# A change to a kernel

A Trainium2 kernel in raw Bass. Each change is traced through the code before it is run; then its result is given, and at the end why.

## The inputs

The reference program's inputs, by name, type and shape:

~~~text
x: float32 [16, 128, 256]
ctx_1024: float32 [16, 128, 256]
g_xattn: float32 [1]
g_ffn: float32 [1]
L0_xattn_ln_g: float32 [256]
L0_xattn_ln_b: float32 [256]
L0_xattn_cln_g: float32 [256]
L0_xattn_cln_b: float32 [256]
L0_xattn_Wq: float32 [256, 1024]
L0_xattn_Wkv: float32 [256, 128]
L0_xattn_Wo: float32 [1024, 256]
L0_xattn_Wff1: float32 [256, 2048]
L0_xattn_Wff2: float32 [1024, 256]
L0_ffn_gate_w: float32 [8, 256]
L0_ffn_up_w: float32 [8, 256, 256]
L0_ffn_up_b: float32 [8, 256]
L0_ffn_down_w: float32 [8, 256, 256]
L0_ffn_down_b: float32 [8, 256]
L0_ffn_sh_up_w: float32 [256, 256]
L0_ffn_sh_up_b: float32 [256]
L0_ffn_sh_down_w: float32 [256, 256]
L0_ffn_sh_down_b: float32 [256]
~~~

## The kernel

This version passes the check below. Parts that the changes do not touch are left out, as marked.

~~~python
from contextlib import ExitStack
import numpy as np
import concourse.bass as bass
from concourse import mybir
F32 = mybir.dt.float32
F32R = mybir.dt.float32r
I32 = mybir.dt.int32
ALU = mybir.AluOpType
ACT = mybir.ActivationFunctionType
AX = mybir.AxisListType
P = 128
NB, D = 16, 256
H, DH = 16, 64
FF = 1024
NE, HID = 8, 256
KT = D // P
NG = NB // 2
GT = 2 * P
NU = 8
NFF = FF // P
EPS = 1e-5
NEWTON = 3
LN_STEPS = 9 + 3 * NEWTON
# ... lines 24 to 44 left out
CHUNKS_A = ["wkv", "wq0", "wq1", "ff1_0", "ff2_0", "wo_0", "ff1_1", "ff1_2", "ff2_1", "wo_1", "ff1_3"]
# ... lines 46 to 49 left out
NCA = len(CHUNKS_A)
NPOS = NE + 1
# ... lines 52 to 54 left out
NTS = NB - 2
NCH = 2 * NTS
TILES = NCH + NE - 1
WINDOW = 4
NWIN = (TILES + 1) // WINDOW
SHIFT = 3
assert (TILES - 3) % WINDOW == 0
# ... lines 62 to 74 stand in the diff
    with stack:
        def sb(name, shape, dt=F32):
            return stack.enter_context(nc.sbuf_tensor(name, shape, dt))
        def sem(name):
            return stack.enter_context(nc.semaphore(name))
# ... lines 80 to 89 left out
        stage = sb("stage", [P, 2, 1024])
        ident = sb("ident", [P, P])
# ... lines 92 to 96 left out
        gates = sb("gates", [P, 2])
        xs = sb("xs", [P, NB, D])
        ct = sb("ct", [P, 2, D])
# ... lines 100 to 106 stand in the diff
        q_t = sb("q_t", [P, 2, H // 2, GT], F32R)
        q = [q_t[:, 0], q_t[:, 1]]
        kz = [sb("kz_h", [P, 2, 2, P], F32R), sb("kz_l", [P, 2, 2, P], F32R)]
# ... lines 110 to 128 left out
        g1 = sb("g1", [P, NB])
        g2 = sb("g2", [P, NB])
        g3 = sb("g3", [P, NB])
        lg, ga = [t.rearrange("p (t e) -> p t e", t=NB) for t in (th[:, 0:P], th[:, P:2 * P])]
        gb, oh1 = [t.rearrange("p (t e) -> p t e", t=NB) for t in (u1[:, 0:P], u1[:, P:2 * P])]
        comb = uf[:, 0:NPOS * NB].rearrange("p (c t) -> p c t", c=NPOS)
        shared = weights[:, 0:2048].rearrange("p (m k n) -> p m k n", m=4, k=KT)
        experts = weights[:, 4096:]
        lo_hot = weights[:, 2048:2048 + WAVE * P].rearrange("p (n c) -> p n c", n=WAVE)
# ... lines 138 to 144 stand in the diff
        token = consts[:, 168:168 + NTS]
        slot_token = consts[:, 192:192 + TILES].bitcast(I32)
        token_slot = consts[:, 240:240 + NCH].bitcast(I32)
        window = consts[0:1, 272:272 + NWIN].bitcast(I32)
        rank = spare[:, 0:NTS * NE].rearrange("p (t e) -> p t e", e=NE)
        slots8 = spare[:, 128:128 + NCH * NE].rearrange("p (t e) -> p t e", e=NE)
# ... lines 151 to 162 stand in the diff
        norm_rows = nc.dram_tensor("norm_rows", (NTS * P, D), F32).ap()
        slot_rows = nc.dram_tensor("slot_rows", (TILES * P, D), F32).ap()
        bias_rows = nc.dram_tensor("bias_rows", (2, 2 * NE + 1, D), F32).ap()
        bank = [stack.enter_context(nc.psum_tensor(f"bank{i}", [P, 512], F32)) for i in range(8)]
        sc_ps, t_ps, pv_ps, out_ps, mix_ps = bank[0:2], bank[2], bank[3], bank[4], bank[5:8]
        up_ps, dn_ps = bank[0:4], bank[4:8]
# ... lines 169 to 171 left out
        x_in = [sem(f"x_in{g}") for g in range(NG)]
# ... lines 173 to 176 left out
        chunk_split_done = [sem(f"chunk_split_done{n}") for n in range(NCA)]
        ring_hi_done = sem("ring_hi_done")
# ... lines 179 to 191 left out
        x1norm_done = sem("x1norm_done")
# ... lines 193 to 209 left out
        wo_done = sem("wo_done")
# ... lines 211 to 218 left out
        shifted_done = sem("shifted_done")
        gexp_done = sem("gexp_done")
        bias_done = sem("bias_done")
# ... lines 222 to 227 stand in the diff
        sort_consts = sem("sort_consts")
        chosen_done = sem("chosen_done")
# ... lines 230 to 235 stand in the diff
        xg_ready = sem("xg_ready")
        tile_up_filled = sem("tile_up_filled")
# ... lines 238 to 243 left out
        y_stored = [sem(f"y_stored{i}") for i in range(4)]
# ... lines 245 to 247 left out
        silu_done = sem("silu_done")
        hh_done = sem("hh_done")
        h_ready = sem("h_ready")
        dn_filled = sem("dn_filled")
        dn_freed = sem("dn_freed")
        written = sem("written")
        block = stack.enter_context(nc.Block())
        def buffer(n):
            if n < NCA:
                i = n % NSTAGE
                return (stage[:, i, :] if i < 2 else spare[:, (i - 2) * 1024:(i - 1) * 1024]), i
            i = (n - NCA) % 4
            return (stage[:, i, :] if i < 2 else pr.rearrange("p s h n -> p (s h n)") if i == 2
                    else spare[:, 1024:2048]), i
# ... lines 262 to 275 left out
        def chunk_split(n):
            c, (src, _) = CHUNKS_A[n], buffer(n)
            i = int(c[-1])
            if c.startswith("wq"):
                return src, wq[0][:, i, :], wq[1][:, i, :]
            if c.startswith("ff1"):
                w = [t.rearrange("p k (h n) -> p (k h) n", h=2)[:, :, 256 * i:256 * i + 256] for t in wf1]
# ... lines 283 to 288 stand in the diff
                c = n - NCA
                s = s.rearrange("p (m k n) -> p m k n", m=2, k=KT)
                pair = (sh_up_w, sh_down_w) if c == 0 else (up_w[c - 1], down_w[c - 1])
                return [(s[:, m], w.rearrange("(k p) n -> p k n", p=P)) for m, w in enumerate(pair)]
# ... lines 293 to 298 left out
            if name.startswith("ff1"):
                src = Wff1.rearrange("(k p) (h n) -> p k h n", p=P, h=2)[:, :, :, 256 * i:256 * i + 256]
                dst = s.rearrange("p (k h n) -> p k h n", k=KT, h=2)
# ... lines 302 to 306 left out
        def landed(eng, n):
            eng.wait_ge(stage_full[buffer(n)[1]], stage_value(n))
        def split(eng, n):
            eng.wait_ge(chunk_split_done[n] if n < NCA else ring_ready, 1 if n < NCA else n - NCA + 1)
# ... lines 311 to 313 left out
        def _(sp):
# ... lines 315 to 317 left out
            def load_ctx(g):
                if g > 0:
                    sp.wait_ge(cnorm_done, g)
                sp.dma_start(ct[:, :, :], ctx_in[2 * g:2 * g + 2].rearrange("b p d -> p b d")
                             ).then_inc(ctx_loaded, 16)
            def load_chunk(n):
                buf = buffer(n)[1]
                before = [m for m in range(n) if buffer(m)[1] == buf]
                if before:
                    split(sp, before[-1])
                for dst, src in chunk_loads(n):
                    sp.dma_start(dst, src).then_inc(stage_full[buf], 16)
# ... lines 330 to 337 left out
            sp.wait_ge(bias_split, 2)
            for a in range(2):
                for at, r in ((0, slice(5, 5 + NE)), (NE, slice(33, 33 + NE)), (2 * NE, slice(32, 33))):
                    sp.dma_start(bias_rows[a, at:at + r.stop - r.start],
                                 xmT[a][r, 0, (NB - 2) * P:NB * P].bitcast(F32)).then_inc(bias_stored, 16)
            load_ctx(2)
            load_chunk(NCA)
            load_chunk(NCA + 1)
            for g in range(NG - 1):
                sp.wait_ge(x1norm_done, g + 1)
                sp.dma_start(norm_rows[g * GT:(g + 1) * GT].rearrange("(b p) d -> p b d", p=P), xn[:, 0:2, :]
# ... lines 349 to 363 stand in the diff
                sp.dma_start(slot_rows[t * P:(t + 1) * P], ys[:, t % 4, :]).then_inc(y_stored[t % 4], 16)
            for s in range(STEPS):
                sp.wait_ge(back_added, 2 * min(TPS * (s + 1), NTS))
                if s == STEPS - 1:
                    sp.wait_ge(dn_freed, USE_DENSE + NE)
                sp.dma_start(out[TPS * s:TPS * (s + 1)].rearrange("b p d -> p b d"), xs[:, TPS * s:TPS * (s + 1), :]
                             ).then_inc(written, 16)
            sp.wait_ge(written, 16 * STEPS)
        @block.gpsimd
        def _(pool):
            pool.memset(ident[:, :], 0.0).then_inc(ident_done, 1)
# ... lines 375 to 378 left out
            pool.dma_start(dbrow[1:NPOS, :], down_b).then_inc(dbrow_in, 16)
# ... lines 380 to 382 left out
            def split_lo(n):
                src, hi, lo = chunk_split(n)
                pool.wait_ge(chunk_hi_done, n)
                pool.tensor_tensor(lo, src, hi.bitcast(F32), ALU.subtract).then_inc(chunk_split_done[n], 1)
            def transposed_lo(dst, count, ready):
                pool.wait_ge(tfh_done, count)
                pool.tensor_tensor(dst[1][:, :, :], tf[:, :, :], dst[0][:, :, :].bitcast(F32), ALU.subtract
                                   ).then_inc(ready, 1)
            def iteration(g, first=False, last=False):
                for s in range(NU):
                    u = g * NU + s
                    pool.wait_ge(rden_done, u + 1)
                    pool.tensor_tensor(pr[:, s % 2], pr[:, s % 2],
                                       rden[:, s % 2, :].unsqueeze(2).broadcast_to((P, 4, P)),
                                       ALU.mult).then_inc(probs_ready, 1)
# ... lines 398 to 413 left out
            iteration(NG - 1, last=True)
            pool.wait_ge(xnT_ready, NG)
            pool.iota(iota_lo, [[1, P]], base=0, channel_multiplier=0, allow_small_or_imprecise_dtypes=True)
            pool.iota(iota_tile, [[1, 40]], base=0, channel_multiplier=0, allow_small_or_imprecise_dtypes=True)
# ... lines 418 to 434 stand in the diff
            pool.wait_ge(ff2_done, NG * NU)
            pool.wait_ge(wo_done, NG * NU)
            pool.memset(ones.bitcast(F32), 1.0)
            pool.memset(brow.bitcast(F32), 0.0).then_inc(brow_zeroed, 1)
            pool.memset(before.bitcast(F32), 1.0).then_inc(sort_consts, 1)
            pool.wait_ge(sort_consts, 2)
            pool.affine_select(out=before, in_=before.bitcast(F32), compare_op=ALU.is_gt, fill=0.0,
                               base=0, pattern=[[1, P]], channel_multiplier=-1).then_inc(sort_consts, 1)
# ... lines 443 to 449 stand in the diff
                pool.indirect_dma_start(rows_g[:, t % 4, :], None, norm_rows[:, :],
                                        bass.IndirectOffsetOnAxis(ap=slot_token[:, t:t + 1], axis=0)
                                        ).then_inc(gathered[t % 4], 16)
            pool.wait_ge(gT_filled, TILES)
            for i in range(4):
                pool.wait_ge(y_stored[i], 16 * len(range(i, TILES, 4)))
# ... lines 456 to 463 left out
        def _(act):
# ... lines 465 to 473 left out
            def transposed_hi(name, g, first, last, dst):
                act.wait_ge(mix_freed, mix_index(name, g, first, last) + 1)
                act.activation(dst[:, :, :], tf[:, :, :], ACT.Copy).then_inc(tfh_done, 1)
            def keys_values_hi(g, first, last):
# ... lines 478 to 486 left out
                act.activation(vv[0][:, :, :], halves(b, 2)[:, :, 0:P], ACT.Copy).then_inc(vh_done, 1)
            def queries_hi(pair, g, first, last):
                b = mix_ps[mix_bank(f"QP{pair}", g, first, last)]
                act.wait_ge(mix_filled, mix_index(f"QP{pair}", g, first, last) + 1)
                act.activation(q[0][:, 2 * pair:2 * pair + 2, :], halves(b, 2), ACT.Copy).then_inc(qh_done, 1)
            def attended_hi(u, very_first):
                act.wait_ge(pv_filled, u + 1)
                if not very_first:
                    act.wait_ge(wo_done, u)
# ... lines 496 to 500 left out
            def probs_hi(u, very_first):
# ... lines 502 to 504 left out
                act.activation(pT[0][:, :], t_ps[:, :], ACT.Copy).then_inc(pTh_done, 1)
            def iteration(g, first=False, last=False):
                for s in range(NU + 2):
# ... lines 508 to 510 left out
                    if 1 <= s <= NU:
# ... lines 512 to 514 left out
                        act.activation(uT[0][:, (s - 1) % 2, :], uf[:, :], ACT.Copy).then_inc(uh_done, 1)
# ... lines 516 to 532 left out
                    if s < NU:
# ... lines 534 to 537 left out
                        act.activation(th[:, :], b[:, GT:2 * GT], ACT.Tanh, scale=0.5).then_inc(tanh_done, 1)
# ... lines 539 to 546 left out
            def split_hi(n):
                src, hi, _ = chunk_split(n)
                landed(act, n)
                act.activation(hi, src, ACT.Copy).then_inc(chunk_hi_done, 1)
# ... lines 551 to 562 left out
            def up_bias(pos):
                act.activation(bias[:, :, :], cols[:, :, bass.ds(pos + 4, 1)], ACT.Copy).then_inc(bias_done, 1)
            def hidden_hi(step, parity, pos, n):
                act.wait_ge(bias_done, pos + 1)
                for m in range(KT):
# ... lines 568 to 570 left out
                    act.activation(hf[:, m, 0:n], up_ps[2 * parity + m][:, 0:n], ACT.Silu,
                                   bias=bias[:, m, :]).then_inc(silu_done, 1)
                    act.wait_ge(silu_done, step * KT + (m + 1))
                    if m == 0:
                        if isinstance(step, int):
                            if step >= 2:
                                act.wait_ge(dn_filled, USE_DOWN[step - 2] + 2 if step < 6 else USE_DENSE + step - 5)
                        else:
                            act.wait_ge(dn_filled, step + (USE_DENSE - 5))
                    act.activation(hh[:, parity, 0, m, 0:n], hf[:, m, 0:n], ACT.Copy).then_inc(hh_done, 1)
            act.wait_ge(cols_done, 1)
            up_bias(0)
# ... lines 583 to 591 stand in the diff
                    if not (isinstance(t, int) and t < 1):
                        act.wait_ge(tile_up_filled, t)
                    act.activation(xg[0][:, (c + 1) % 2], halves(bank[(c + 1) % 2], 4)[:, 0:2, :], ACT.Copy
                                   ).then_inc(xgh_done, 1)
                if runs(t):
                    act.wait_ge(tile_up_filled, t + 1)
# ... lines 598 to 603 stand in the diff
                        act.wait_ge(tile_down_filled, t - 2)
# ... lines 605 to 616 stand in the diff
            with act.Fori(0, NE // 2 - 1) as i:
                for j in range(2):
                    up_bias(i * 2 + (3 + j))
                    hidden_hi(i * 2 + (STEPS + 2 + j), j, i * 2 + (3 + j), GT)
        @block.vector
        def _(dve):
            def norm_step(call, k, lo, hi, g_ctx, g_x, g_x1, after):
                c = slice(lo, hi)
                if k == 0:
                    if after:
                        dve.wait_ge(*after)
                else:
                    dve.wait_ge(ln_step, ln_base(call) + k)
                if k < 3:
                    tiles = [None if g_ctx is None else [ct[:, i, :] for i in range(2)],
                             None if g_x is None else x_tiles(g_x), None if g_x1 is None else x_tiles(g_x1)][k]
                    if tiles:
                        for i, t in enumerate(tiles):
                            done = dve.bn_stats(bn[:, 2 * k + i, :], t)
                    else:
                        done = dve.memset(rt[:, c], 0.0)
                elif k == 3:
                    dve.tensor_tensor(mean[:, c], bn[:, c, 1], bn[:, c, 4], ALU.add)
                    dve.tensor_tensor(rt[:, c], bn[:, c, 1], bn[:, c, 4], ALU.subtract)
                    done = dve.tensor_tensor(var[:, c], bn[:, c, 2], bn[:, c, 5], ALU.add)
                elif k == 4:
                    done = dve.tensor_tensor(rt[:, c], rt[:, c], rt[:, c], ALU.mult)
                elif k == 5:
                    done = dve.scalar_tensor_tensor(var[:, c], rt[:, c], D / 4.0, var[:, c], ALU.mult, ALU.add)
                elif k == 6:
                    dve.tensor_scalar(mean[:, c], mean[:, c], 0.5, None, ALU.mult)
                    for at, a, b in ((slice(0, 2), 1.0, EPS), (slice(2, 4), 1.0 + EPS, EPS * EPS), (slice(4, 6), 1.0, EPS)):
                        if lo <= at.start < hi:
                            done = dve.tensor_scalar(var[:, at], var[:, at], a / D, b, ALU.mult, ALU.add)
                elif k == 7:
                    done = dve.tensor_scalar(rt[:, c].bitcast(I32), var[:, c].bitcast(I32), 1, None,
                                             ALU.logical_shift_right)
                elif k == 8:
                    done = dve.tensor_scalar(ry[:, c].bitcast(I32), rt[:, c].bitcast(I32), -1.0, float(RSQRT_GUESS),
                                             ALU.mult, ALU.add)
                elif k % 3 == 0:
                    done = dve.tensor_tensor(rt[:, c], ry[:, c], ry[:, c], ALU.mult)
                elif k % 3 == 1:
                    done = dve.scalar_tensor_tensor(rt[:, c], rt[:, c], -0.5, var[:, c], ALU.mult, ALU.mult)
                else:
                    done = dve.scalar_tensor_tensor(ry[:, c], rt[:, c], 1.5, ry[:, c], ALU.add, ALU.mult)
                done.then_inc(ln_step, 1)
            def norm_apply(call, tiles, dst, col, done):
                dve.wait_ge(ln_step, ln_base(call) + LN_STEPS)
                for i, t in enumerate(tiles):
                    last = dve.tensor_scalar(dst[:, i, :], t, mean[:, col + i:col + i + 1], ry[:, col + i:col + i + 1],
                                             ALU.subtract, ALU.mult)
                last.then_inc(done, 1)
            def x_tiles(g):
                return [xs[:, bass.ds(g * 2 + i, 1), :].rearrange("p a n -> p (a n)") for i in range(2)]
# ... lines 672 to 703 left out
            def early_lo(n):
                src, hi, lo = chunk_split(n)
# ... lines 706 to 764 left out
            def iteration(g, first=False, last=False):
# ... lines 766 to 843 left out
                dve.wait_ge(wo_done, g * NU + NU)
# ... lines 845 to 855 left out
            def link(ins):
                nonlocal links
                links += 1
                ins.then_inc(link_done, 1)
                dve.wait_ge(link_done, links)
# ... lines 861 to 865 left out
            def add_tiles(use, bank_of, t0, pos):
                dve.wait_ge(dn_filled, use + 1)
                dve.wait_ge(dn_freed, use)
                for i in range(2):
                    t = t0 + i
                    done = dve.scalar_tensor_tensor(
                        xs[:, t, :], dn_ps[bank_of % 4][:, i * D:(i + 1) * D],
                        comb[:, bass.ds(pos, 1), t:t + 1].rearrange("p a n -> p (a n)"), xs[:, t, :],
                        ALU.mult, ALU.add)
                done.then_inc(dn_freed, 1)
            def add_shared(j):
# ... lines 877 to 889 stand in the diff
            def per_tile(v, t0, t1):
                return v[:, t0:t1].unsqueeze(2).broadcast_to((P, t1 - t0, NE))
            def gate_first(t0, t1, count):
                T = slice(t0, t1)
                dve.wait_ge(gexp_done, count)
                link(dve.tensor_reduce(g2[:, T], ga[:, T, :], AX.X, ALU.add))
                link(dve.reciprocal(g3[:, T], g2[:, T]))
                link(dve.tensor_tensor(ga[:, T, :], ga[:, T, :], per_tile(g3, t0, t1), ALU.mult))
                link(dve.tensor_reduce(g1[:, T], ga[:, T, :], AX.X, ALU.max))
                link(dve.tensor_tensor(gb[:, T, :], ga[:, T, :], per_tile(g1, t0, t1), ALU.is_equal))
                link(dve.tensor_tensor(gb[:, T, :], gb[:, T, :], rio[:, T, :], ALU.mult))
                link(dve.tensor_reduce(g3[:, T], gb[:, T, :], AX.X, ALU.max))
                link(dve.tensor_tensor(oh1[:, T, :], rio[:, T, :], per_tile(g3, t0, t1), ALU.is_equal))
            def gate_second(t0, t1):
                T = slice(t0, t1)
                link(dve.scalar_tensor_tensor(lg[:, T, :], oh1[:, T, :], -2.0, ga[:, T, :], ALU.mult, ALU.add))
                link(dve.tensor_reduce(g2[:, T], lg[:, T, :], AX.X, ALU.max))
                link(dve.tensor_tensor(gb[:, T, :], lg[:, T, :], per_tile(g2, t0, t1), ALU.is_equal))
                link(dve.tensor_tensor(gb[:, T, :], gb[:, T, :], rio[:, T, :], ALU.mult))
                link(dve.tensor_reduce(g3[:, T], gb[:, T, :], AX.X, ALU.max))
                link(dve.tensor_tensor(lg[:, T, :], rio[:, T, :], per_tile(g3, t0, t1), ALU.is_equal))
            def gate_weights(t0, t1):
                T = slice(t0, t1)
                link(dve.scalar_tensor_tensor(g3[:, T], g1[:, T], 1e-20, g2[:, T], ALU.add, ALU.add))
                link(dve.reciprocal(g3[:, T], g3[:, T]))
# ... lines 915 to 921 stand in the diff
            dve.memset(chosen[:, NTS * NE:].bitcast(F32), 0.0)
            dve.tensor_tensor(chosen[:, 0:NTS * NE].rearrange("p (t e) -> p t e", e=NE), oh1[:, 0:NTS, :],
                              lg[:, 0:NTS, :], ALU.add).then_inc(chosen_done, 1)
            hidden_lo(1, 1, ST)
# ... lines 926 to 932 stand in the diff
            a8, b8, c8 = small[:, 0:NE], small[:, NE:2 * NE], small[:, 2 * NE:3 * NE]
            link(dve.tensor_scalar(a8.bitcast(I32), pos[:, NTS, :], P - 1.0, None, ALU.add))
# ... lines 935 to 943 left out
            dve.scalar_tensor_tensor(rank[:, :, :], other.unsqueeze(1).broadcast_to((P, NTS, NE)), float(P),
                                     pos[:, 0:NTS, :], ALU.mult, ALU.add).then_inc(dn_freed, 1)
            dve.wait_ge(dn_freed, USE_RANK + 1)
            dve.tensor_tensor(slots8[:, 0:NTS, :], rank[:, :, :], oh1[:, 0:NTS, :], ALU.mult)
            link(dve.tensor_tensor(slots8[:, NTS:NCH, :], rank[:, :, :], lg[:, 0:NTS, :], ALU.mult))
            fslot, ilo, ihi, flo, fhi = [small[:, 32 + 32 * i:32 + 32 * i + NCH] for i in range(5)]
            link(dve.tensor_reduce(fslot, slots8, AX.X, ALU.add))
            link(dve.tensor_copy(token_slot, fslot))
            dve.tensor_scalar(ilo.bitcast(I32), token_slot, P - 1, None, ALU.bitwise_and)
            link(dve.tensor_scalar(ihi.bitcast(I32), token_slot, 7, None, ALU.logical_shift_right))
# ... lines 954 to 971 stand in the diff
            link(dve.tensor_scalar(tile_expert, tile_expert, NE - 1.0, None, ALU.min))
            by_window = tile_expert.rearrange("p (w k) -> p w k", k=WINDOW)
            link(dve.tensor_copy(pack, by_window[:, 0:NWIN, 0]))
            for k in range(1, WINDOW + 2):
# ... lines 976 to 989 stand in the diff
                    dve.tensor_tensor(xg[1][:, (c + 1) % 2], halves(bank[(c + 1) % 2], 4)[:, 0:2, :],
                                      xg[0][:, (c + 1) % 2].bitcast(F32), ALU.subtract).then_inc(xg_ready, 1)
# ... lines 992 to 995 left out
                if runs(t - 2):
                    dve.wait_ge(tile_down_filled, t - 1)
                    b = (c + 2) % 4
                    if isinstance(t, int):
                        if t >= 6:
                            dve.wait_ge(y_stored[b], 16 * ((t - 2) // 4))
                    else:
# ... lines 1003 to 1022 stand in the diff
                    if i is None:
                        dve.wait_ge(back_in[t % 3], 32 * (t // 3 + 1))
                        at, src, w = xs[:, t, :], back(n + c), (g1, g2)[c][:, t:t + 1]
                        dve.wait_ge(back_added, n + c) if n + c else None
                    else:
                        dve.wait_ge(back_in[t], i * 32 + 32)
                        at = xs[:, bass.ds(i * 3 + t, 1), :].rearrange("p a n -> p (a n)")
                        src = xmT_t[:, bass.ds(i, 1), (n + c) * D:(n + c + 1) * D].rearrange("p a n -> p (a n)").bitcast(F32)
# ... lines 1031 to 1033 left out
                    dve.scalar_tensor_tensor(at, src, w, at, ALU.mult, ALU.add).then_inc(back_added, 1)
# ... lines 1035 to 1046 left out
        def _(pe):
# ... lines 1048 to 1062 left out
            def norm_T(name, g, first, last, gn):
# ... lines 1064 to 1066 left out
                transposes(b, xn[:, 0:2] if isx else xn[:, 2:4]).then_inc(mix_filled, 1)
# ... lines 1068 to 1090 left out
            def logits(b, g):
                for k in range(KT):
                    done = matmul3(b[:, 0:GT], [w[:, k, :] for w in gw],
                                   [t[:, k, bass.ds(g * GT, GT)] for t in xmT], k == 0, k == KT - 1)
                return done
# ... lines 1096 to 1108 left out
            def iteration(g, first=False, last=False):
# ... lines 1110 to 1112 left out
                for s in range(NU + 2):
# ... lines 1114 to 1135 left out
                    if s == 5 and not first:
                        b = mix("X1T", g, first, last)
                        pe.wait_ge(x1norm_done, g)
                        transposes(b, xn[:, 0:2]).then_inc(mix_filled, 1)
                    if s == 6 and not last:
                        norm_T("TXc", g, first, last, g + 1)
                    if s == 7 and not first:
# ... lines 1143 to 1145 left out
                        logits(b, g - 1).then_inc(mix_filled, 1)
# ... lines 1147 to 1202 left out
            with pe.Fori(1, NG - 1) as g:
                iteration(g)
            iteration(NG - 1, last=True)
# ... lines 1206 to 1217 stand in the diff
                        pe.wait_ge(silu_done, step * KT + (m - 2 * KT + 1))
                    for k in range(KT):
                        done = matmul3(up_ps[2 * parity + m][:, 0:n], [w(a, k, m * P, P) for a in range(2)],
                                       [t[:, k, tokens:tokens + n] for t in xmT], k == 0, k == KT - 1)
                    done.then_inc(up_filled, 1)
            def down(step, parity, w, bias_row, b, pair):
                for i in range(2):
                    t = 2 * pair + i
                    add_bias(b[:, i * D:(i + 1) * D], bias_row)
                    for k in range(KT):
                        done = matmul3(b[:, i * D:(i + 1) * D], [hh[:, parity, a, k, t * P:(t + 1) * P] for a in range(2)],
                                       [w(2 + a, k, 0, D) for a in range(2)], False, k == KT - 1)
                done.then_inc(dn_filled, 1)
            def shared_w(m, k, at, n):
# ... lines 1232 to 1237 left out
            def shared_up(j):
                up(j, j % 2, shared_w, j * ST, ST)
# ... lines 1240 to 1246 stand in the diff
                pe.wait_ge(h_ready, e * KT + (STEPS * KT + KT))
                down(e + STEPS, parity, expert_w(e), e * D + NE * D, down_bank(e + USE_DENSE, parity), 0)
            pe.wait_ge(exp_done, NG * NU)
            pe.wait_ge(pT_ready, NG * NU)
            pe.wait_ge(o_ready, NG * NU)
            pe.wait_ge(mix_freed, len(MIX_PRO) + len(MIX_FIRST) + (NG - 2) * len(MIX_MID) + len(MIX_LAST))
            pe.wait_ge(x1_done, NG)
            b = down_bank(USE_LT)
            for t in range(NTS):
                done = pe.transpose(b[:, t * NE:(t + 1) * NE], lgT[:, t * P:(t + 1) * P], ident[0:NE, 0:NE])
            done.then_inc(dn_filled, 1)
# ... lines 1258 to 1264 stand in the diff
            pe.wait_ge(sort_consts, 3)
            pe.wait_ge(chosen_done, 1)
            pe.matmul(b[:, 0:n], before, chosen, start=True, stop=False, skip_group_check=True)
            for d in range(1, NTS + 1):
                done = pe.matmul(b[:, d * NE:n], ones, chosen[:, 0:n - d * NE], start=False, stop=d == NTS,
                                 skip_group_check=True)
# ... lines 1271 to 1298 stand in the diff
                    if loop:
                        pe.wait_ge(gathered[g], loop[0] * 16 + 16 * ((3 + loop[1]) // 4 + 1))
                    else:
                        pe.wait_ge(gathered[g], 16 * ((t + 1) // 4 + 1))
                    b = bank[(c + 1) % 2]
# ... lines 1304 to 1309 stand in the diff
                    pe.wait_ge(xg_ready, t + 1)
                    add_bias(b, e * D)
# ... lines 1312 to 1315 left out
                if runs(t - 1):
                    pe.wait_ge(tile_silu_done, t)
                    b = bank[4 + (c + 1) % 2]
# ... lines 1319 to 1328 stand in the diff
                    for kt in range(KT):
                        done = matmul3(b, [x[c % 2][:, kt, :] for x in hsT],
# ... lines 1331 to 1345 stand in the diff
            for e in range(2, NE):
                dense_up(e, e % 2)
# ... lines 1348 to 1366 left out
~~~

## The check

Each version is built for the chip and then run in the instruction-level simulator with its race detector on. The run must end, and the outputs must be finite and agree with the reference within bounds. A version can fail by a data race, a semaphore race, a deadlock, NaN or inf, wrong values, a read of memory that it has not written, or a refusal by the build. The simulator fills memory that was never written with NaN and refuses most reads of bytes that still belong to an earlier tile.

## Change 1, to the kernel above

~~~diff
--- before.py
+++ after.py
@@ -62,13 +62,10 @@
 TCOLS = TILES + TILES % 2
 WAVE = NTS
 USE_LT = 0
-USE_DOWN = [1, 4, 6, 12]
+USE_DOWN = [1, 4, 6, 9]
 USE_RANK = 3
 USE_X1T = 8
-USE_IDS = 9
-USE_GL = 10
-USE_LT2 = 11
-USE_DENSE = 14
+USE_DENSE = 11
 def program(nc, x, ctx_in, g_xattn, g_ffn, ln_g, ln_b, cln_g, cln_b, Wq, Wkv, Wo, Wff1, Wff2,
             gate_w, up_w, up_b, down_w, down_b, sh_up_w, sh_up_b, sh_down_w, sh_down_b, out):
     stack = ExitStack()
@@ -100,7 +97,7 @@
         xn = sb("xn", [P, 4, D])
         tf = sb("tf", [P, KT, GT])
         acts = sb("acts", [P, 9 * 512], F32R)
-        xnT, cnT, uT = [[acts[:, 512 * i:512 * (i + 1)].rearrange("p (k n) -> p k n", k=2) for i in (n, n + 1)]
+        cnT, xnT, uT = [[acts[:, 512 * i:512 * (i + 1)].rearrange("p (k n) -> p k n", k=2) for i in (n, n + 1)]
                         for n in (0, 2, 4)]
         pT = [acts[:, 512 * i:512 * (i + 1)] for i in (6, 7)]
         oT = [acts[:, 4096 + D * i:4096 + D * (i + 1)].rearrange("p (k n) -> p k n", k=2) for i in (0, 1)]
@@ -138,7 +135,7 @@
         chosen = weights[:, 4096 - (NTS + 1) * NE:4096]
         hi_hot = [t.rearrange("p a b n -> p (a b n)")[:, 0:WAVE * TCOLS].rearrange("p (n c) -> p n c", n=WAVE)
                   for t in kz]
-        brow = acts[:, 0:(2 * NE + 1) * D]
+        shared_brow, brow = acts[:, 0:D], acts[:, D:D + 2 * NE * D]
         ones, before = vv[0][:, 0, :], vv[0][:, 1, :]
         consts = tf.rearrange("p k n -> p (k n)")
         iota_lo, iota_tile = consts[:, 0:P], consts[:, P:P + 40]
@@ -151,12 +148,13 @@
         small = spare[:, 384:576]
         tile_cmp = spare[0:1, 576:576 + 40 * NE].rearrange("p (t e) -> p t e", e=NE)
         tile_expert = spare[0:1, 900:940]
+        is_tile = ct.rearrange("p a n -> p (a n)")[:, 0:WAVE * TCOLS]
         pack = spare[0:1, 940:940 + NWIN]
         rows_g = spare[:, 0:4 * D].rearrange("p (s n) -> p s n", s=4)
         xg = kz
         hs = ct
         hsT = [wkk, wv]
-        ys = xn
+        ys = stage[:, 0, :].rearrange("p (s n) -> p s n", s=4)
         last_lgT = all_rows[0:NE, :]
         hh = q_t.rearrange("p a m n -> p (a m n)").rearrange("p (s a m n) -> p s a m n", s=2, a=2, m=KT)
         hf = xn.rearrange("p a n -> p (a n)").rearrange("p (m n) -> p m n", m=KT)
@@ -222,6 +220,8 @@
         comb_done = sem("comb_done")
         bias_split = sem("bias_split")
         bias_stored = sem("bias_stored")
+        shared_zeroed = sem("shared_zeroed")
+        shared_brow_in = sem("shared_brow_in")
         brow_zeroed = sem("brow_zeroed")
         brow_in = sem("brow_in")
         rows_stored = sem("rows_stored")
@@ -230,6 +230,8 @@
         hot_done = sem("hot_done")
         wave_used = sem("wave_used")
         sorted_done = sem("sorted_done")
+        last_logits_filled = sem("last_logits_filled")
+        last_logits_copied = sem("last_logits_copied")
         gathered = [sem(f"gathered{i}") for i in range(4)]
         gT_filled = sem("gT_filled")
         xgh_done = sem("xgh_done")
@@ -283,6 +285,9 @@
                 return src.rearrange("p (k n) -> p k n", k=4), w[0], w[1]
             w = [t[:, 4 * i:4 * i + 4, :] for t in (wf2 if c.startswith("ff2") else wo)]
             return src.rearrange("p (k n) -> p k n", k=4), w[0], w[1]
+        def expert_split(c):
+            dst = shared if c == 0 else experts[:, (c - 1) * 2048:c * 2048].rearrange("p (m k n) -> p m k n", m=4, k=KT)
+            return buffer(NCA + c)[0].rearrange("p (m k n) -> p m k n", m=2, k=KT), dst
         def chunk_loads(n):
             s, _ = buffer(n)
             if n >= NCA:
@@ -349,15 +354,21 @@
                              ).then_inc(rows_stored, 16)
                 if g + 3 < NG:
                     load_ctx(g + 3)
+            sp.wait_ge(bias_stored, 16 * 6)
+            sp.wait_ge(shared_zeroed, 1)
+            for a in range(2):
+                sp.dma_start(shared_brow[32 * a:32 * a + 1, :].bitcast(F32), bias_rows[a, 2 * NE:2 * NE + 1]
+                             ).then_inc(shared_brow_in, 16)
             sp.wait_ge(pT_filled, NG * NU)
             load_chunk(NCA + 2)
-            sp.wait_ge(bias_stored, 16 * 6)
+            sp.wait_ge(dn_filled, USE_LT + 1)
+            load_chunk(NCA + 3)
+            load_chunk(NCA + 4)
             sp.wait_ge(brow_zeroed, 1)
             for a in range(2):
                 sp.dma_start(brow[32 * a:32 * a + 1, :].bitcast(F32),
-                             bias_rows[a].rearrange("(o r) d -> o (r d)", o=1)).then_inc(brow_in, 16)
-            sp.wait_ge(dn_filled, USE_LT + 1)
-            for c in range(3, NPOS):
+                             bias_rows[a, 0:2 * NE].rearrange("(o r) d -> o (r d)", o=1)).then_inc(brow_in, 16)
+            for c in range(5, NPOS):
                 load_chunk(NCA + c)
             for t in range(TILES):
                 sp.wait_ge(y_copied, t + 1)
@@ -418,17 +429,18 @@
             pool.iota(token, [[P, NTS]], base=0, channel_multiplier=1, allow_small_or_imprecise_dtypes=True
                       ).then_inc(sort_consts, 1)
             def split_expert(c):
-                src = buffer(NCA + c)[0].rearrange("p (m k n) -> p m k n", m=2, k=KT)
-                dst = shared if c == 0 else experts[:, (c - 1) * 2048:c * 2048].rearrange(
-                    "p (m k n) -> p m k n", m=4, k=KT)
+                src, dst = expert_split(c)
                 landed(pool, NCA + c)
-                for m in range(2):
-                    pool.tensor_scalar(dst[:, 2 * m], src[:, m], 1.0, None, ALU.mult).then_inc(ring_hi_done, 1)
-                pool.wait_ge(ring_hi_done, 2 * c + 2)
+                if c < 2:
+                    for m in range(2):
+                        done = pool.tensor_scalar(dst[:, 2 * m], src[:, m], 1.0, None, ALU.mult)
+                    done.then_inc(ring_hi_done, 1)
+                pool.wait_ge(ring_hi_done, c + 1)
                 for m in range(2):
                     done = pool.tensor_tensor(dst[:, 2 * m + 1], src[:, m], dst[:, 2 * m].bitcast(F32), ALU.subtract)
                 done.then_inc(ring_ready, 1)
             pool.wait_ge(mix_filled, mix_index("QP3", NG - 1, False, True) + 1)
+            pool.memset(shared_brow.bitcast(F32), 0.0).then_inc(shared_zeroed, 1)
             split_expert(0)
             pool.wait_ge(mix_filled, mix_index("FF7", NG - 1, False, True) + 1)
             split_expert(1)
@@ -443,7 +455,7 @@
             for c in range(2, NPOS):
                 split_expert(c)
             pool.wait_ge(rows_stored, 16 * (NG - 1))
-            pool.wait_ge(dn_freed, USE_IDS + 1)
+            pool.wait_ge(sorted_done, 1)
             for t in range(TILES):
                 if t >= 4:
                     pool.wait_ge(gT_filled, t - 3)
@@ -583,9 +595,21 @@
             act.wait_ge(shifted_done, 1)
             act.activation(ga[:, 0:NTS, :], gb[:, 0:NTS, :], ACT.Exp).then_inc(gexp_done, 1)
             act.wait_ge(rows_stored, 16 * (NG - 1))
+            def expert_hi(c):
+                src, dst = expert_split(c)
+                landed(act, NCA + c)
+                act.activation(dst[:, 0::2], src, ACT.Copy).then_inc(ring_hi_done, 1)
             hidden_hi(0, 0, 0, ST)
+            act.wait_ge(wo_done, NG * NU)
+            act.wait_ge(ring_hi_done, 2)
+            expert_hi(2)
+            expert_hi(3)
             hidden_hi(1, 1, 0, ST)
+            for c in (4, 5, 6):
+                expert_hi(c)
             hidden_hi(2, 0, 0, ST)
+            for c in (7, 8):
+                expert_hi(c)
             def tile_step(t, c, loop):
                 if runs(t + 1):
                     act.wait_ge(gT_filled, t + 2)
@@ -598,6 +622,9 @@
                     if not (isinstance(t, int) and t < 2):
                         act.wait_ge(hT_filled, t - 1)
                     act.activation(hs[:, c % 2, :], bank[2 + c % 2][:, 0:HID], ACT.Silu).then_inc(tile_silu_done, 1)
+                if loop is None and t == 3:
+                    act.wait_ge(shifted_done, 2)
+                    act.activation(ga[:, NTS:NB, :], gb[:, NTS:NB, :], ACT.Exp).then_inc(gexp_done, 1)
                 if runs(t - 1):
                     act.wait_ge(hT_filled, t)
                     if not (isinstance(t, int) and t < 3):
@@ -605,12 +632,8 @@
                     act.activation(hsT[0][(c + 1) % 2][:, :, :], halves(bank[4 + (c + 1) % 2], 4)[:, 0:2, :], ACT.Copy
                                    ).then_inc(hTh_done, 1)
             tile_loop(act, tile_step)
-            for i in range(4):
-                act.wait_ge(y_stored[i], 16 * len(range(i, TILES, 4)))
             hidden_hi(3, 1, 0, ST)
             up_bias(1)
-            act.wait_ge(shifted_done, 2)
-            act.activation(ga[:, NTS:NB, :], gb[:, NTS:NB, :], ACT.Exp).then_inc(gexp_done, 1)
             hidden_hi(STEPS, 0, 1, GT)
             up_bias(2)
             hidden_hi(STEPS + 1, 1, 2, GT)
@@ -877,13 +900,12 @@
                 for half in range(2):
                     add_tiles(USE_DOWN[j] + half, USE_DOWN[j] + half, TPS * j + 2 * half, 0)
             def add_dense(e, parity):
-                add_tiles(e + USE_DENSE, 2 + parity, NTS, e + 1)
-            def gate_logits(t0, t1, use, count):
+                add_tiles(e + USE_DENSE, USE_DENSE + parity, NTS, e + 1)
+            def gate_logits(t0, t1, b, count, filled, copied):
                 T, n = slice(t0, t1), t1 - t0
-                dve.wait_ge(dn_filled, use + 1)
-                dve.tensor_copy(lg[:, T, :], dn_ps[use % 4][:, 0:n * NE].rearrange("p (t e) -> p t e", t=n)
-                                ).then_inc(dn_freed, 1)
-                dve.wait_ge(dn_freed, use + 1)
+                dve.wait_ge(*filled)
+                dve.tensor_copy(lg[:, T, :], b[:, 0:n * NE].rearrange("p (t e) -> p t e", t=n)).then_inc(copied[0], 1)
+                dve.wait_ge(*copied)
                 link(dve.tensor_reduce(g1[:, T], lg[:, T, :], AX.X, ALU.max))
                 dve.tensor_tensor(gb[:, T, :], lg[:, T, :], per_tile(g1, t0, t1), ALU.subtract).then_inc(shifted_done, 1)
                 dve.wait_ge(shifted_done, count)
@@ -915,7 +937,7 @@
                 link(dve.tensor_scalar(g3[:, T], g3[:, T], gates[:, 1:2], None, ALU.mult))
                 dve.tensor_tensor(g1[:, T], g1[:, T], g3[:, T], ALU.mult)
                 link(dve.tensor_tensor(g2[:, T], g2[:, T], g3[:, T], ALU.mult))
-            gate_logits(0, NTS, USE_LT, 1)
+            gate_logits(0, NTS, dn_ps[USE_LT], 1, (dn_filled, USE_LT + 1), (dn_freed, USE_LT + 1))
             gate_first(0, NTS, 1)
             hidden_lo(0, 0, ST)
             gate_second(0, NTS)
@@ -926,7 +948,10 @@
             link(dve.memset(comb[:, 0, :], 1.0))
             link(dve.tensor_scalar(comb[:, 0, :], comb[:, 0, :], gates[:, 1:2], None, ALU.mult))
             add_shared(0)
-            gate_weights(0, NTS)
+            def last_norm(steps):
+                for k in steps:
+                    norm_step(NG + 1, k, 4, 6, None, None, NG - 1, (x1norm_done, NG - 1))
+            last_norm(range(0, 6))
             dve.wait_ge(dn_filled, USE_RANK + 1)
             dve.wait_ge(sort_consts, 3)
             pos = dn_ps[USE_RANK % 4][:, 0:(NTS + 1) * NE].rearrange("p (t e) -> p t e", e=NE)
@@ -954,18 +979,19 @@
             dve.tensor_copy(flo, ilo.bitcast(I32))
             link(dve.tensor_copy(fhi, ihi.bitcast(I32)))
             def hots(w):
-                dve.tensor_tensor(hi_hot[w], fhi[:, w * WAVE:(w + 1) * WAVE].unsqueeze(2).broadcast_to((P, WAVE, TCOLS)),
-                                  iota_tile[:, 0:TCOLS].unsqueeze(1).broadcast_to((P, WAVE, TCOLS)), ALU.is_equal)
-                for n in range(WAVE):
-                    done = dve.tensor_scalar(lo_hot[:, n, :], iota_lo, flo[:, w * WAVE + n:w * WAVE + n + 1],
-                                             token[:, n:n + 1], ALU.is_equal, ALU.mult)
-                done.then_inc(hot_done, 1)
+                eq = is_tile.rearrange("p (n c) -> p n c", n=WAVE)
+                link(dve.tensor_tensor(eq, fhi[:, w * WAVE:(w + 1) * WAVE].unsqueeze(2).broadcast_to((P, WAVE, TCOLS)),
+                                       iota_tile[:, 0:TCOLS].unsqueeze(1).broadcast_to((P, WAVE, TCOLS)), ALU.is_equal))
+                dve.tensor_tensor(hi_hot[w], eq, token.unsqueeze(2).broadcast_to((P, WAVE, TCOLS)), ALU.mult)
+                dve.tensor_tensor(lo_hot, flo[:, w * WAVE:(w + 1) * WAVE].unsqueeze(2).broadcast_to((P, WAVE, P)),
+                                  iota_lo.unsqueeze(1).broadcast_to((P, WAVE, P)), ALU.is_equal).then_inc(hot_done, 1)
             hots(0)
             hidden_lo(2, 0, ST)
             add_shared(1)
-            for k in range(LN_STEPS):
-                norm_step(NG + 1, k, 4, 6, None, None, NG - 1, (x1norm_done, NG - 1))
-            norm_apply(NG + 1, x_tiles(NG - 1), ct[:, :, :], 4, x1norm_done)
+            dve.wait_ge(wave_used, 1)
+            hots(1)
+            add_shared(2)
+            gate_weights(0, NTS)
             link(dve.tensor_tensor(tile_cmp, iota_tile[0:1, :].unsqueeze(2).broadcast_to((1, 40, NE)),
                                    ends[0:1, :].unsqueeze(1).broadcast_to((1, 40, NE)), ALU.is_ge))
             link(dve.tensor_reduce(tile_expert, tile_cmp, AX.X, ALU.add))
@@ -976,14 +1002,29 @@
                 link(dve.scalar_tensor_tensor(pack, by_window[:, k // WINDOW:k // WINDOW + NWIN, k % WINDOW],
                                               float(1 << (SHIFT * k)), pack, ALU.mult, ALU.add))
             link(dve.tensor_copy(window, pack))
-            dve.wait_ge(wave_used, 1)
-            hots(1)
-            add_shared(2)
+            dve.wait_ge(wave_used, 2)
+            dve.tensor_copy(slot_token, bank[3][:, 0:TILES]).then_inc(sorted_done, 1)
+            last_norm(range(6, LN_STEPS))
+            norm_apply(NG + 1, x_tiles(NG - 1), ct[:, :, :], 4, x1norm_done)
             dve.wait_ge(dn_filled, USE_X1T + 1)
             dve.wait_ge(bias_stored, 16 * 6)
             x1_split(NG - 1, dn_ps[USE_X1T % 4]).then_inc(dn_freed, 1)
-            dve.wait_ge(dn_filled, USE_IDS + 1)
-            dve.tensor_copy(slot_token, dn_ps[USE_IDS % 4][:, 0:TILES]).then_inc(dn_freed, 1)
+            def last_gate(t):
+                if t == 1:
+                    dve.wait_ge(last_logits_filled, 1)
+                    dve.tensor_copy(last_lgT, bank[6][0:NE, D:2 * D]).then_inc(last_logits_copied, 1)
+                if t == 2:
+                    gate_logits(NTS, NB, bank[7][:, D:], 2, (last_logits_filled, 2), (last_logits_copied, 2))
+                if t == 3:
+                    gate_first(NTS, NB, 2)
+                if t == 4:
+                    gate_second(NTS, NB)
+                if t == 5:
+                    gate_weights(NTS, NB)
+                    dve.tensor_tensor(oh1[:, NTS:NB, :], oh1[:, NTS:NB, :], per_tile(g1, NTS, NB), ALU.mult)
+                    link(dve.tensor_tensor(lg[:, NTS:NB, :], lg[:, NTS:NB, :], per_tile(g2, NTS, NB), ALU.mult))
+                    link(dve.tensor_tensor(comb[:, 1:NPOS, NTS:NB].rearrange("p e t -> p t e"), oh1[:, NTS:NB, :],
+                                           lg[:, NTS:NB, :], ALU.add))
             def tile_step(t, c, loop):
                 if runs(t + 1):
                     dve.wait_ge(xgh_done, t + 2)
@@ -1003,20 +1044,12 @@
                         i, j = loop
                         dve.wait_ge(y_stored[b], i * 16)
                     dve.tensor_copy(ys[:, b, :], bank[6 + c % 2][:, 0:D]).then_inc(y_copied, 1)
+                if loop is None:
+                    last_gate(t)
             tile_loop(dve, tile_step)
-            dve.wait_ge(dn_filled, USE_GL + 1)
-            dve.tensor_copy(last_lgT, dn_ps[USE_GL % 4][0:NE, 0:GT]).then_inc(dn_freed, 1)
             hidden_lo(3, 1, ST)
-            gate_logits(NTS, NB, USE_LT2, 2)
-            gate_first(NTS, NB, 2)
             hidden_lo(STEPS, 0, GT)
             add_shared(3)
-            gate_second(NTS, NB)
-            gate_weights(NTS, NB)
-            dve.tensor_tensor(oh1[:, NTS:NB, :], oh1[:, NTS:NB, :], per_tile(g1, NTS, NB), ALU.mult)
-            link(dve.tensor_tensor(lg[:, NTS:NB, :], lg[:, NTS:NB, :], per_tile(g2, NTS, NB), ALU.mult))
-            link(dve.tensor_tensor(comb[:, 1:NPOS, NTS:NB].rearrange("p e t -> p t e"), oh1[:, NTS:NB, :],
-                                   lg[:, NTS:NB, :], ALU.add))
             def add_back(t, i=None):
                 n = 2 * t
                 for c in range(2):
@@ -1206,12 +1239,13 @@
             def down_bank(use, parity=None):
                 if parity is not None:
                     pe.wait_ge(dn_freed, use - 1)
-                    return dn_ps[2 + parity]
+                    return dn_ps[(USE_DENSE + parity) % 4]
                 if use >= 4:
                     pe.wait_ge(dn_freed, use - 3)
                 return dn_ps[use % 4]
             def add_bias(b, row):
-                pe.matmul(b, ones, brow[:, bass.ds(row, D)], start=True, stop=False, skip_group_check=True)
+                pe.matmul(b, ones, shared_brow if row is None else brow[:, bass.ds(row, D)], start=True, stop=False,
+                          skip_group_check=True)
             def up(step, parity, w, tokens, n):
                 for m in range(KT):
                     if not (isinstance(step, int) and step < 2):
@@ -1240,7 +1274,7 @@
             def shared_down(j):
                 pe.wait_ge(h_ready, KT * j + KT)
                 for pair in range(2):
-                    down(j, j % 2, shared_w, 2 * NE * D, down_bank(USE_DOWN[j] + pair), pair)
+                    down(j, j % 2, shared_w, None, down_bank(USE_DOWN[j] + pair), pair)
             def dense_up(e, parity):
                 up(e + STEPS, parity, expert_w(e), NTS * P, GT)
             def dense_down(e, parity):
@@ -1258,7 +1292,8 @@
             split(pe, NCA)
             shared_up(0)
             shared_up(1)
-            pe.wait_ge(brow_in, 32)
+            pe.wait_ge(shared_brow_in, 32)
+            pe.wait_ge(sort_consts, 3)
             shared_down(0)
             b = down_bank(USE_RANK)
             n = (NTS + 1) * NE
@@ -1271,28 +1306,28 @@
             done.then_inc(dn_filled, 1)
             shared_up(2)
             shared_down(1)
-            shared_down(2)
             def slot_tokens(b, w):
                 pe.wait_ge(hot_done, w + 1)
                 for n in range(WAVE):
                     done = pe.matmul(b[:, 0:TCOLS], lo_hot[:, n, :], hi_hot[w][:, n, :], start=w + n == 0,
                                      stop=w == 1 and n == WAVE - 1, skip_group_check=True)
                 return done
+            ids = bank[3]
+            pe.wait_ge(silu_done, 2 * KT)
+            slot_tokens(ids, 0).then_inc(wave_used, 1)
+            shared_down(2)
+            slot_tokens(ids, 1).then_inc(wave_used, 1)
             b = down_bank(USE_X1T)
-            ids = down_bank(USE_IDS)
-            slot_tokens(ids, 0).then_inc(wave_used, 1)
             pe.wait_ge(x1norm_done, NG)
             transposes(b, ct[:, :, :]).then_inc(dn_filled, 1)
-            slot_tokens(ids, 1).then_inc(dn_filled, 1)
             for n in range(NE):
                 split(pe, NCA + 1 + n)
-            pe.wait_ge(dn_freed, USE_IDS + 1)
+            pe.wait_ge(brow_in, 32)
+            pe.wait_ge(sorted_done, 1)
+            pe.wait_ge(dn_freed, USE_X1T + 1)
             experts_of = None
             def tile_step(t, c, loop):
                 nonlocal experts_of
-                if (isinstance(t, int) and t in (-1, TILES - 1)) or (loop and loop[1] == 0):
-                    w = loop[0] if loop else 0 if t < 0 else NWIN - 1
-                    experts_of = pe.value_load(window[0:1, bass.ds(w, 1)], min_val=0, max_val=(1 << (6 * SHIFT)) - 1)
                 k = loop[1] if loop else t - 2 if t < WINDOW + 2 else t - 2 - (NWIN - 1) * WINDOW
                 if runs(t + 1):
                     g = (c + 1) % 4
@@ -1304,6 +1339,9 @@
                     for kt in range(KT):
                         done = pe.transpose(b[:, kt * P:(kt + 1) * P], rows_g[:, g, kt * P:(kt + 1) * P], ident[:, :])
                     done.then_inc(gT_filled, 1)
+                if (isinstance(t, int) and t in (-1, TILES - 1)) or (loop and loop[1] == 0):
+                    w = loop[0] if loop else 0 if t < 0 else NWIN - 1
+                    experts_of = pe.value_load(window[0:1, bass.ds(w, 1)], min_val=0, max_val=(1 << (6 * SHIFT)) - 1)
                 if runs(t):
                     e = (experts_of >> (SHIFT * (k + 2))) & (NE - 1)
                     b = bank[2 + c % 2][:, 0:HID]
@@ -1319,10 +1357,20 @@
                     for kt in range(KT):
                         done = pe.transpose(b[:, kt * P:(kt + 1) * P], hs[:, (c + 1) % 2, kt * P:(kt + 1) * P], ident[:, :])
                     done.then_inc(hT_filled, 1)
+                if loop is None and t == 0:
+                    logits(bank[6][:, D:], NG - 1).then_inc(last_logits_filled, 1)
+                if loop is None and t == 1:
+                    pe.wait_ge(last_logits_copied, 1)
+                    for i in range(2):
+                        done = pe.transpose(bank[7][:, D + i * NE:D + (i + 1) * NE], last_lgT[:, i * P:(i + 1) * P],
+                                            ident[0:NE, 0:NE])
+                    done.then_inc(last_logits_filled, 1)
                 if runs(t - 2):
                     e = (experts_of >> (SHIFT * k)) & (NE - 1)
                     b = bank[6 + c % 2][:, 0:D]
                     pe.wait_ge(hT_ready, t - 1)
+                    if loop is None and t in (2, 3):
+                        pe.wait_ge(last_logits_copied, t - 1)
                     if not (isinstance(t, int) and t < 4):
                         pe.wait_ge(y_copied, t - 3)
                     add_bias(b, e * D + NE * D)
@@ -1331,15 +1379,9 @@
                                        [expert_w(e)(2 + a, kt, 0, D) for a in range(2)], False, kt == KT - 1)
                     done.then_inc(tile_down_filled, 1)
             tile_loop(pe, tile_step)
+            shared_up(3)
+            dense_up(0, 0)
             pe.wait_ge(y_copied, TILES)
-            logits(down_bank(USE_GL), NG - 1).then_inc(dn_filled, 1)
-            shared_up(3)
-            b = down_bank(USE_LT2)
-            pe.wait_ge(dn_freed, USE_GL + 1)
-            for t in range(2):
-                done = pe.transpose(b[:, t * NE:(t + 1) * NE], last_lgT[:, t * P:(t + 1) * P], ident[0:NE, 0:NE])
-            done.then_inc(dn_filled, 1)
-            dense_up(0, 0)
             shared_down(3)
             dense_up(1, 1)
             dense_down(0, 0)
~~~

### Trace

1. Hunks, in order.
 - Constants: `USE_DOWN` ends in 9; `USE_DENSE` becomes 11; IDS, GL and LT2 leave the use sequence.
 - `cnT`/`xnT` swap inside `acts`; `shared_brow` is cols 0:256, `brow` 256:4352; `is_tile` lies over `ct`; `ys` moves from `xn` to `stage[:,0]`.
 - Four semaphores are added. `expert_split` is shared by Pool and ACT.
 - SP: shared bias row loaded early; chunks 3 and 4 ahead of `brow`.
 - Pool: high halves only for c<2; gathers gated on `sorted_done`.
 - ACT: `expert_hi` 2..8, last Exp at t==3, `y_stored` waits dropped.
 - DVE: norm split 0..5 / 6.., new `hots`, moved `gate_weights`, `slot_token` from bank 3, `last_gate` in tile steps 1..5.
 - PE: ids in bank 3, last logits in banks 6/7 columns 256:, value_load moved, tail reordered.

2. Use numbering. PE order of `dn_filled`: LT 1; down(0) 2,3; rank 4; down(1) 5,6; down(2) 7,8; X1T 9; down(3) 10,11; dense 12..19. DVE frees in the same order, 9 after `x1_split`, then 11, then 19. SP waits `USE_DENSE + NE` = 19. Dense e=0: PE waits `dn_freed` 10 and takes `dn_ps[11%4]` = dn_ps[3]; e=1 waits 11 and takes dn_ps[0]; e=2 waits 12, freed by e=0, and reuses dn_ps[3]. `add_tiles` with `USE_DENSE + parity` reads 3 and 0. Down(3) uses dn_ps[1] and dn_ps[2]. Counts and banks agree.

3. `hidden_hi` thresholds: step 2 waits 3, step 3 waits 6, step 4 waits 8, step 5 waits 11, step 6 waits 12. Each guards the `hh` parity of step-2; none is ahead of its producer on PE.

4. Is `shared_brow` zeroed while cnT[0] is still read? The memset follows `mix_filled` for QP3 of the last iteration. Keys and values of that group precede its scores on PE, but the K/V lines are left out, so their exact position is unseen. The xnT still in use now sits at 1024:2048, outside 0:256; the swap makes that true. `brow` ends at 256+4096 = 4352, as before, and is zeroed after `ff2_done` and `wo_done`. The later memset does not touch 0:256.

5. Ones operand. PE formerly reached `ones` through `brow_in`. Now `pe.wait_ge(sort_consts, 3)` precedes `shared_down(0)`; the third increment is the affine_select, behind `memset(ones)` on Pool. The Trainium skill (GPSIMD Engine Reference) warns that consecutive Pool instructions are no barrier between cores, yet each core does its own shares in order and completion needs all eight, so `ones` is written by then.

6. Ring. Pool raises `ring_hi_done` to 1 and 2; ACT waits 2, then raises 3..9, and Pool waits c+1. SP reload of buffer 2 (chunk 6) waits `ring_ready` 3, after Pool's subtract, which is after ACT's copy of chunk 2. Does ACT overwrite FF2 weights still in use? `hidden_hi(0)` needs `shared_up(0)`, behind the whole iteration on PE; matmuls complete in program order, as the TensorE page states. ACT also waits `wo_done`. `dst[:, 0::2]` is [P,2,2,256], equal to `src`.

7. Deadlock around the ring. ACT sits in chunks 4,5,6 before `hidden_hi(2)`. Chunk 5 needs `brow_zeroed` and `ring_ready` 2; chunk 6 needs `ring_ready` 3; Pool supplies all without DVE's later work. SP needs `dn_filled` 1, which PE gives before `shared_up(0)`. No cycle appears.

8. `hots`. 14*36 = 504 columns fit `ct`'s 512. `eq` is linked before its product. `hi_hot` now carries the token, `lo_hot` is 0/1; the product sum is unchanged, and tokens up to 1791 need 11 bits whichever operand holds them. `hots(1)` rewrites `lo_hot` after `wave_used` 1; `hi_hot[1]` is the other kz. `ct` is later rewritten by `norm_apply` on the same engine, before PE's X1T transposes.

9. Bank 3 as ids. `shared_up(1)` wrote banks 2,3; `pe.wait_ge(silu_done, 2 * KT)` waits for ACT's last read. `shared_up(2)` uses 0,1; `shared_down(2)` uses uses 6,7, that is banks 6,7. So the accumulation spanning waves 0 and 1 is not cleared. DVE copies after `wave_used` 2, and PE waits `sorted_done` before tiles write bank 3 (t=1).

10. Gathers over `spare[:, 0:1024]`. Pool waits `sorted_done`; on DVE the readers of `small`, `pack` and `tile_expert` all come earlier, through `link(... window, pack)`. Nothing after `sorted_done` in the printed DVE code writes those columns.

11. `ys` on stage 0. Chunks 0, 4 and 8 use it. DVE's first write follows `tile_down_filled` 1, and PE has waited `split(pe, NCA+8)` = `ring_ready` 9. ACT's removed `y_stored` waits protected `hf` against `ys` in `xn`; that alias is gone. Slot reuse: loop i, j has tile 4i+j and waits 16*i on `y_stored[j]`, correct.

12. Last logits. PE t=0 writes bank 6 cols 256:512, no group open there; DVE t=1 copies it, raising copied to 1. PE t=1 waits that, after its own `hT_filled` 1, which DVE t=1 needs through ACT. Then bank 7 is transposed into; DVE t=2 copies, copied = 2. Do whole-bank clears or collisions strike? PE t=2 waits 1 before bank 6, t=3 waits 2 before bank 7. The PSUM page treats a bank × quadrant as the collision unit, and these waits cover whole banks.

13. Exp cycle check. DVE t=2 raises `shifted_done` 2 without waiting for ACT's Exp. ACT t=3 reaches Exp after up of tile 3, which needs `xg_ready` 4 from DVE t=2, ahead of `last_gate(2)`. DVE waits `gexp_done` 2 only at the end of t=3, after `hTh_done`, which ACT gives after Exp, and PE's down of tile 1 needs copied 2 only. The chain ends. t=1..5 are static: the arithmetic `loop[0]*16 + 16*((3+loop[1])//4+1)` matches t = 4i+2+j from t=6, so `last_gate` and PE's t values meet.

14. Tail. `shared_up(3)` and `dense_up(0)` write banks 2,3 and 0,1 before `y_copied`. PE has already waited `tile_silu_done` 35 and `xg_ready` 35, so those banks are read out. Banks 5 and 6 for down(3) come after `y_copied`. `x1_split` reached `dn_freed` 9, waited before the loop, so xmT's last tokens exist. Pool's back-gathers into xmT are in left-out lines, as is the storage of `all_rows`, now written during the tile loop.

15. Norm and gates. `last_norm(range(0, 6))` reads tiles 14,15, untouched by add_shared(0..2). Steps 6.. continue the same `ln_step` count. `gate_weights(0,NTS)` uses only g1..g3 and precedes add_back. The moved value_load still precedes the use of `experts_of` in the same step, and `window` precedes `sorted_done`.

16. Weighing. No printed line yields a fault. The riskiest new access is the early `shared_brow` memset over cnT; the printed wait on QP3 and the swap close it as far as visible, with K/V position and `all_rows` aliasing the residue. The forecast is that the version passes.

Verdict before the run: it passes the check (chance of passing: 82 in 100).

### Result

The version passed the check.

## Why change 1 passed

A near version failed with a data race:

~~~text
PsumBankConflict: PSUM bank conflict (core 0): PE WRITE(bank7) and the earlier DVE READ(bank7) both use PSUM bank 7, partitions 0-31, and nothing orders them: the earlier instruction is DVE instruction #974 and engine PE is only synchronized with DVE instructions through #972.
Prior Instruction I-2648 : DVE TensorCopy wait:S[last_logits_filled]>=2 out=[dt.float32@th_set+112:[[256, 128], [1, 16]]] in=[dt.float32@bank7_set+256:[[512, 128], [1, 16]]]  update:S[last_logits_copied]++1
[cut]
~~~

From that version to this one:

~~~diff
--- before.py
+++ after.py
@@ -1370,4 +1370,6 @@
                     b = bank[6 + c % 2][:, 0:D]
                     pe.wait_ge(hT_ready, t - 1)
+                    if loop is None and t in (2, 3):
+                        pe.wait_ge(last_logits_copied, t - 1)
                     if not (isinstance(t, int) and t < 4):
                         pe.wait_ge(y_copied, t - 3)
~~~

The fragile place is PSUM banks 6 and 7, which now hold the last logits in columns 256: while the tile loop's down products use columns 0:256. The line that keeps it right is `pe.wait_ge(last_logits_copied, t - 1)` for t in (2, 3).

The near version lacks only that wait. Its message names the DVE TensorCopy I-2648, waiting `last_logits_filled` >= 2 and reading `bank7` at +256: the copy in `gate_logits` at DVE step t=2. The PE write is likely the `add_bias` of tile 1 at t=3, since `bank[6 + c % 2]` is then bank 7.

At t=3 PE waits `hT_ready` 2, but DVE step t=2 calls `last_gate(t)` last, after its tile work. `y_copied` is waited only from t=4. So PE was synchronized only up to DVE #972, while the copy is #974. With the wait, PE needs `last_logits_copied` 2, which that copy increments.

The t=2 wait repeats one PE already made at t=1 before its transposes, so bank 6 was ordered without it.

The rule comes from the message and agrees with the Trainium skill's PSUM page: a TensorE write and a VectorE read collide by bank × quadrant, disjoint columns included. Neither version is shown on a chip (not run).

The trace in hindsight. The forecast was right. Step 12 decided it: it traced both banks and quoted that t=3 waits 2 before bank 7, though step 16 named the `shared_brow` memset as riskiest instead.

Step 13 is false in "PE's down of tile 1 needs copied 2 only": `pe.wait_ge(hT_ready, t - 1)` makes it wait `hT_ready` 2 as well, which creates no cycle. Step 15 is false in "uses only g1..g3": `gate_weights` also reads `gates[:, 1:2]`.

Steps 4 and 14 left open the key/value position, the storage of `all_rows` and Pool's back-gathers into xmT; the pass settles these for the simulator. Step 13's static range t=1..5 was inferred, since `tile_loop` is left out.

To carry over. When new results are placed in spare columns of a PSUM bank that a pipeline reuses, check that the next writer of that bank on another engine waits on an increment that covers the read, such as the reader's own semaphore, not only on an increment issued earlier in the reader's step.
